# A change to a kernel

A Trainium2 kernel in raw Bass. Each change is traced through the code before it is run; then its result is given, and at the end why.

## The inputs

The reference program's inputs, by name, type and shape:

~~~text
x: float32 [3125, 64]
src: int32 [53125]
dst: int32 [53125]
edge_attr_16: float32 [53125, 16]
L0_gnn_W1: float32 [64, 64]
L0_gnn_b1: float32 [64]
L0_gnn_W2: float32 [64, 64]
L0_gnn_b2: float32 [64]
L0_gnn_gamma: float32 [64]
L0_gnn_beta: float32 [64]
L1_gnn_W1: float32 [64, 256]
L1_gnn_b1: float32 [256]
L1_gnn_W2: float32 [256, 256]
L1_gnn_b2: float32 [256]
L1_gnn_W3: float32 [256, 64]
L1_gnn_b3: float32 [64]
L2_gnn_enc_W: float32 [64, 64]
L2_gnn_enc_b: float32 [64]
L2_gnn_msg_W1: float32 [3, 144, 64]
L2_gnn_msg_b1: float32 [3, 64]
L2_gnn_msg_W2: float32 [3, 64, 64]
L2_gnn_msg_b2: float32 [3, 64]
L2_gnn_gru_Wih: float32 [3, 64, 192]
L2_gnn_gru_Whh: float32 [3, 64, 192]
L2_gnn_gru_bih: float32 [3, 192]
L2_gnn_gru_bhh: float32 [3, 192]
L2_gnn_ro_W1: float32 [64, 64]
L2_gnn_ro_b1: float32 [64]
L2_gnn_ro_W2: float32 [64, 64]
L2_gnn_ro_b2: float32 [64]
L3_gnn_W1: float32 [64, 64]
L3_gnn_a_src1: float32 [64]
L3_gnn_a_dst1: float32 [64]
L3_gnn_b1: float32 [64]
L3_gnn_W2: float32 [64, 64]
L3_gnn_a_src2: float32 [64]
L3_gnn_a_dst2: float32 [64]
L3_gnn_b2: float32 [64]
~~~

## The kernel

This version passes the check below. Parts that the changes do not touch are left out, as marked.

~~~python
from contextlib import ExitStack
import concourse.bass as bass
from concourse import mybir
F32 = mybir.dt.float32
I32 = mybir.dt.int32
I16 = mybir.dt.int16
BF16 = mybir.dt.bfloat16
ALU = mybir.AluOpType
ACT = mybir.ActivationFunctionType
AX = mybir.AxisListType
P = 128
N, E, D = 3125, 53125, 64
NT = -(-N // P)
NP = NT * P
COLS, GROUPS = 8, 4
SPAN = COLS * GROUPS
L = -(-E // P)
L = -(-L // SPAN) * SPAN
EP = P * L
NG = L // COLS
TRIPS = L // SPAN
RING, QRING, ERING = 8, 4, 4
W = D + 1
WG = D + 2
HID = 256
EF = 16
CH = 512
NC = -(-NP // CH)
# ... lines 29 to 31 left out
NLAYER = 3
# ... lines 33 to 53 left out
    return not any(u in name for u in UNFILLED)
# ... lines 55 to 61 left out
for _name, _c in ORDER:
    if is_filled(_name):
        _count["P"] += 1
        FILLED_AT[_name, _c] = _count["P"]
# ... lines 66 to 74 stand in the diff
        out, n = [], 0
        for h in sorted(set(self.hot), reverse=True):
            js = [j for j in range(GROUPS) if self.hot[j] == h]
            out.append((h, js, n))
            n += h * len(js)
# ... lines 80 to 87 stand in the diff
BANKS_BEFORE = [sum(w.banks for w in PASSES[:k]) * TRIPS for k in range(len(PASSES) + 1)]
GATHERED = []
_seen = [0] * RING
for _k in range(len(PASSES)):
    for _g in range(NG):
# ... lines 93 to 100 stand in the diff
    return (k * NG + g) // RING
# ... lines 102 to 105 left out
class Chain:
    def __init__(self, eng, sem):
        self.eng, self.sem, self.n = eng, sem, 0
    def link(self, ins):
        ins.then_inc(self.sem, 1)
        self.n += 1
        self.eng.wait_ge(self.sem, self.n)
# ... lines 113 to 116 left out
def build(nc, a, out):
    with ExitStack() as ctx:
        ctx.enter_context(nc.allow_non_contiguous_dma(reason="a few columns of one value per partition"))
        def sb(name, shape, dt=F32):
            return ctx.enter_context(nc.sbuf_tensor(name, shape, dt))
        def sem(name):
            return ctx.enter_context(nc.semaphore(name))
        def dram(name, shape, dt=F32):
            return nc.dram_tensor(name, shape, dt, kind="Internal").ap()
        tab = [dram(f"tab{k}", (NP, WG if k >= 5 else D)) for k in range(7)]
        qtab = [dram(f"qtab{l}", (NP, D)) for l in range(NLAYER)]
        adtab = [dram(f"adtab{l}", (NP, 2)) for l in range(2)]
        q_at_start = dram("q_at_start", (EP, D))
        ad_at_start = dram("ad_at_start", (EP, 2))
# ... lines 131 to 136 stand in the diff
        FM = [big[:, PLACE[k] * NP:(PLACE[k] + 1) * NP] for k in range(8)]
        spans = sb("spans", [P, NP])
        src_i = sb("src_i", [P, L], I32)
        dst_f = sb("dst_f", [P, L + 1])
        same = sb("same", [P, L])
        pen = sb("pen", [P, L])
        running_max = sb("running_max", [P, L + 1])
        ad_e = sb("ad_e", [P, L, 2])
        xN = sb("xN", [P, NT, D])
        yN = sb("yN", [P, NT, W])
# ... lines 147 to 153 stand in the diff
        zero_row = sb("zero_row", [P, WG])
        opener = sb("opener", [P, 256 + 3 * WG], BF16)
        q_row = sb("q_row", [P, NLAYER, D])
        ad_row = sb("ad_row", [P, 2, 2])
        ident = sb("ident", [P, P])
        ones = sb("ones", [P, 1])
        node_i = sb("node_i", [P, NT], I32)
        node_f = sb("node_f", [P, NT])
        edge_row = sb("edge_row", [P, NT])
        count = sb("count", [P, NT])
        first = sb("first", [P, NT])
# ... lines 165 to 175 left out
        tail = sb("tail", [P, 2])
# ... lines 177 to 186 left out
        pair = sb("pair", [P, 2, 2, COLS])
# ... lines 188 to 203 left out
        c1 = sb("c1", [P, 4])
# ... lines 205 to 211 stand in the diff
        w_n = sb("w_n", [P, NLAYER, P])
        b_z, b_r = sb("b_z", [P, NLAYER, 2]), sb("b_r", [P, NLAYER, 2])
        b_n = sb("b_n", [P, NLAYER, 2])
        ro1, ro2, c_ro = sb("ro1", [P, D]), sb("ro2", [D, D]), sb("c_ro", [D, 2])
        gw = sb("gw", [D, 2, D])
# ... lines 217 to 230 stand in the diff
        dst_tail = ad_e[:].rearrange("p l o -> p (l o)")[:, 0:14].bitcast(I32)
        ps = ctx.enter_context(nc.psum_tensor("ps", [P, 8, 512], F32))
        src_in, edges_in, x_in, weights_in = sem("src_in"), sem("edges_in"), sem("x_in"), sem("weights_in")
        hot_src_in, hot_src_made, hot_src_out = sem("hot_src_in"), sem("hot_src_made"), sem("hot_src_out")
        consts_made = sem("consts_made")
        zero_made, zeros_out = sem("zero_made"), sem("zeros_out")
        rows_ready, rows_in, rows_used = sem("rows_ready"), sem("rows_in"), sem("rows_used")
        first_ready, first_out, first_in = sem("first_ready"), sem("first_out"), sem("first_in")
        prep_done = sem("prep_done")
        pens_ready, pens_turned = sem("pens_ready"), sem("pens_turned")
        lasts_ready, lasts_turned = sem("lasts_ready"), sem("lasts_turned")
        filled, done_a, done_v = sem("filled"), sem("done_a"), sem("done_v")
        vchain = sem("vchain")
# ... lines 244 to 249 stand in the diff
        q_in = [sem(f"q_in{s}") for s in range(QRING)]
        ef_in = [sem(f"ef_in{s}") for s in range(ERING)]
        edge_product, edge_added = sem("edge_product"), sem("edge_added")
        edge_summed, clipped = sem("edge_summed"), sem("clipped")
        summed = sem("summed")
        gap_ready, weighted = sem("gap_ready"), sem("weighted")
        sums_in = [sem(f"sums_in{c}") for c in range(NC)]
        table_out, qtable_out = sem("table_out"), sem("qtable_out")
        q_scattered, q_row_in = sem("q_scattered"), sem("q_row_in")
# ... lines 259 to 265 left out
        OPEN = 8
        def done(name, c):
            return (done_a if WHO[name] == "A" else done_v), DONE_AT[name, c]
        src_d, dst_d, x_d, ef_d = a["src"], a["dst"], a["x"], a["edge_attr_16"]
        FILL = lambda name, c: (filled, FILLED_AT[name, c])
        STATE = FM[1][D:P]
        pq = FM[6].rearrange("p (t d) -> p t d", t=NT)
        def chunk_of(table, c):
            return table.rearrange("(t p) d -> p t d", p=P)[:, tiles(c).start:tiles(c).stop]
        def chunk(x, c, width=D):
            return x[:, tiles(c).start:tiles(c).stop, 0:width]
        def rows_of(k, g):
            return ringG[:, slot_of(k, g), 0:COLS * PASSES[k].width]
# ... lines 279 to 286 stand in the diff
        ad_g = ad_at_start.rearrange("(p l) d -> p (l d)", p=P)
        wih, whh = (a[f"L2_gnn_gru_W{n}"].rearrange("l k n -> k l n") for n in ("ih", "hh"))
        bih, bhh = (a[f"L2_gnn_gru_b{n}"].rearrange("l (g d) -> d l g", g=3) for n in ("ih", "hh"))
        weight_loads = [
# ... lines 291 to 297 left out
            (c13[:], a["L1_gnn_b3"].unsqueeze(1)),
# ... lines 299 to 306 stand in the diff
            (w_rz[D:P, :, 0:D], whh[:, :, D:2 * D]), (w_rz[D:P, :, D:P], whh[:, :, 0:D]),
            (w_n[0:D, :, 0:D], wih[:, :, 2 * D:]), (w_n[D:P, :, D:P], whh[:, :, 2 * D:]),
            (b_r[D:P, :, 0], bih[:, :, 0]), (b_r[D:P, :, 1], bhh[:, :, 0]),
            (b_z[0:D, :, 0], bih[:, :, 1]), (b_z[0:D, :, 1], bhh[:, :, 1]),
            (b_n[D:P, :, 0], bih[:, :, 2]), (b_n[D:P, :, 1], bhh[:, :, 2]),
            (ro1[D:P], a["L2_gnn_ro_W1"]), (ro2[:], a["L2_gnn_ro_W2"]),
# ... lines 313 to 324 stand in the diff
            sp.dma_start(src_i[:], src_d).then_inc(src_in, 16)
            for n in range(len(HOT_SETS)):
                sp.dma_start(hot_stage[n][:], a[f"hot_src{n}"]).then_inc(hot_src_in, 16)
            sp.dma_start(dst_i, dst_d[:, 0:L - 14]).then_inc(edges_in, 16)
            sp.dma_start(dst_tail, dst_d[:, L - 14:L]).then_inc(edges_in, 16)
            sp.dma_start(beside_i[1:P, 0:1], dst_d[0:P - 1, L - 1:L]).then_inc(edges_in, 16)
# ... lines 331 to 334 left out
            def load_sources(k, i):
# ... lines 336 to 349 stand in the diff
                    sp.wait_ge(edge_summed, l * NG + g - QRING + 2)
                sp.dma_start(ringQ[:, g % QRING, :], q_g[:, g * COLS * D:(g + 1) * COLS * D]
                             ).then_inc(q_in[g % QRING], 16)
            def store_sums(k, g):
                w = PASSES[k].width
                sp.wait_ge(summed, k * NG + g + 1)
                sp.dma_start((sums_g if w == D else sums_wg)[:, g * COLS * w:(g + 1) * COLS * w], rows_of(k, g)
                             ).then_inc(slot_open[slot_of(k, g)], 16)
            def trip(k, i, l=None):
                if i == 0:
                    load_sources(k, 2)
                if i + 3 < TRIPS:
                    load_sources(k, i + 3)
                for j in range(GROUPS):
                    g = i * GROUPS + j
                    if l is not None:
                        if g + ERING < NG:
                            load_edges(l, g + ERING)
                        if g + QRING - 1 < NG and g:
                            load_starts(l, g + QRING - 1)
                    store_sums(k, g)
# ... lines 371 to 381 stand in the diff
            sp.wait_ge(first_out, 32)
            sp.dma_start(nxt[:], first_d[1:NP + 1].rearrange("(t p) o -> p (t o)", p=P)).then_inc(first_in, 16)
# ... lines 384 to 397 stand in the diff
                    load_edges(l, g)
                for c in range(NC):
                    sp.wait_ge(*done(f"pq{l}", c))
                    sp.dma_start(chunk_of(tab[2 + l], c), chunk(pq, c)).then_inc(table_out, 16)
                    sp.dma_start(chunk_of(qtab[l], c), chunk(pq, c, 2 * D)[:, :, D:]).then_inc(qtable_out, 16)
                sp.wait_ge(q_scattered, 16 * NT * (l + 1))
# ... lines 404 to 427 left out
        def _(pool):
# ... lines 429 to 483 left out
            for l in range(2):
# ... lines 485 to 490 left out
                pool.wait_ge(adtab_out, 16 * NC * (l + 1))
# ... lines 492 to 495 left out
        def _(act):
            def evict(k, i):
# ... lines 498 to 508 stand in the diff
                act.wait_ge(edge_summed, l * NG + g + 1)
                nc.scalar.activation(rows_of(2 + l, g), rows_of(2 + l, g), ACT.Relu).then_inc(clipped, 1)
            def weigh(l, g):
                act.wait_ge(gap_ready, l * NG + g + 1)
                nc.scalar.activation(expo[:, g % 2], pair[:, g % 2], ACT.Exp).then_inc(weighted, 1)
                act.wait_ge(weighted, (l * NG + g) * (COLS + 2) + 1)
                rows = rows_of(5 + l, g).rearrange("p (u d) -> p u d", d=WG)
                at = g * COLS + 1
                nc.scalar.copy(rows[:, :, 0], running_max[:, at:at + COLS]).then_inc(weighted, 1)
                for u in range(COLS):
# ... lines 519 to 524 stand in the diff
                        g = i * GROUPS + j
                        if k == 0:
                            zero_starts(g)
                        elif 2 <= k < 5:
# ... lines 529 to 536 stand in the diff
# ... lines 537 to 541 left out
            def bank(c, lo=0, hi=D):
# ... lines 543 to 612 left out
        def _(v):
# ... lines 614 to 635 left out
            def start_piece(k, i, q):
                way, m = PASSES[k], k * TRIPS + i
                if q == 0:
                    v.wait_ge(src_hot_in[m % 2], 16 * (m // 2 + 1))
                if i == 0:
                    if q == 0 and k:
                        v.wait_ge(bank_done, BANKS_BEFORE[k])
                elif q < len(TILES) - 1:
                    v.wait_ge(hot_used, (len(TILES) - 1) * (m - 1) + q + 1)
# ... lines 645 to 655 stand in the diff
                    start_piece(k, i, q)
                    for x in range(len(TILES[q])):
                        make_tile(k, i, q, x)
            def take_products(k, i):
                way, m, first_g = PASSES[k], k * TRIPS + i, i * GROUPS
                part, w, s0 = parts_of(way), way.width, slot_of(k, first_g)
                v.wait_ge(evicted, OPEN + BANKS_BEFORE[k] + (i + 1) * way.banks)
                link(v.tensor_tensor(part[:, :, 1], part[:, :, 1], part[:, :, 2], ALU.add))
                if stores_before(k, first_g):
# ... lines 665 to 671 stand in the diff
                v.sem_inc(parts_used, 1)
# ... lines 673 to 680 left out
            def pooled_trip(k, i):
                take_products(k, i)
                ahead = i + 2 if i + 2 < TRIPS else None
                for j in range(GROUPS):
                    g = i * GROUPS + j
                    s = slot_of(k, g)
                    rows = rows_of(k, g)
                    v.wait_ge(gathered[s], 16 * GATHERED[k * NG + g])
                    for u in range(COLS):
                        if u == 0:
                            if g:
                                v.wait_ge(summed, k * NG + g)
                        else:
                            v.wait_ge(vchain, row_done)
                        ins = running(k, g, u, rows, before_of(k, g))
                        if u < COLS - 1:
                            row_done = chain.mark(ins)
                        else:
                            ins.then_inc(summed, 1)
                        if ahead is not None:
                            if u == 1:
                                start_piece(k, ahead, j)
                            if u:
                                make_tile(k, ahead, j, u - 1)
            def message_trip(l, i):
# ... lines 706 to 708 left out
                for j in range(GROUPS):
                    g = i * GROUPS + j
                    s = slot_of(k, g)
                    rows, q = rows_of(k, g), ringQ[:, g % QRING, :]
# ... lines 713 to 724 stand in the diff
                        if x < COLS and after is not None:
# ... lines 726 to 818 left out
            def message_table(l):
                def go(c):
                    v.wait_ge(*FILL(f"pq{l}", c))
                    return v.tensor_tensor(chunk(pq, c, P), banked(c, P), b_pq[:, l, :].unsqueeze(1).to_broadcast(
# ... lines 823 to 828 stand in the diff
# ... lines 829 to 831 left out
            link(v.memset(running_max[:, 0:1], -BIG))
# ... lines 833 to 838 stand in the diff
            v.wait_ge(edges_in, 6 * 16)
            link(v.tensor_copy(dst_f[:, 0:L - 14], dst_i))
# ... lines 841 to 843 left out
            link(v.tensor_copy(tail[:], tail_i[:]))
# ... lines 845 to 881 stand in the diff
            link(v.tensor_scalar(no_edge[:], has[:], BIG, -BIG, ALU.mult, ALU.add))
            link(v.tensor_scalar(tmp[:], nxt[:], -1.0 - EP, None, ALU.add))
            link(v.tensor_tensor(tmp[:], tmp[:], has[:], ALU.mult))
            link(v.tensor_scalar(tmp[:], tmp[:], float(EP), None, ALU.add))
            link(v.tensor_copy(end_i[:], tmp[:]))
# ... lines 887 to 899 stand in the diff
# ... lines 900 to 922 left out
            v.tensor_tensor(bn[:, 7:8], c0[:, 3:4], bn[:, 6:7], ALU.subtract).then_inc(bn_scale_ready, 1)
            run_wave("gin0_end", {"l0_back": back("l0_back"), "l0_norm": norm("l0", xN)})
            split_table(1, xN[:])
            make_unit(1, 0)
# ... lines 927 to 932 stand in the diff
# ... lines 933 to 1041 left out
        def _(pe):
# ... lines 1043 to 1070 left out
            def product(pairs, rows=D):
                def go(c):
                    n = cols(c)
                    for q, (wt, x) in enumerate(pairs):
                        mm = pe.matmul(ps[0:rows, c, 0:n.stop - n.start], wt, x[:, n], start=(q == 0),
# ... lines 1076 to 1078 left out
            def node_product(x, wt, width):
                def go(c):
                    for j, t in enumerate(tiles(c)):
                        mm = pe.matmul(ps[:, c, j * P:j * P + width], x[:, t * P:(t + 1) * P], wt, start=True,
# ... lines 1083 to 1155 stand in the diff
                "l1_w1a": product([(w11[:, 0:P], FM[0][0:D])], P), "l1_w1b": product([(w11[:, P:HID], FM[0][0:D])], P),
# ... lines 1157 to 1159 left out
                "l2_T": turn(xN), "enc": product([(enc_w[:], FM[0][0:D])], P),
# ... lines 1161 to 1166 stand in the diff
                        f"agg{l}": product([(w_m2[:, l, :], FM[0][0:W])]),
# ... lines 1168 to 1171 left out
                if l < NLAYER - 1:
                    work[f"pq{l + 1}"] = node_product(STATE, w_pq[D:P, l + 1, :], 2 * D)
                run_wave(f"gru{l}", work)
# ... lines 1175 to 1183 stand in the diff
                pe.transpose(ps[:, 7, 0:1], car_row[:, 1, :], ones[0:1, :]).then_inc(carries_turned, 1)
# ... lines 1185 to 1200 left out
    for n, hot in enumerate(HOT_SETS):
# ... lines 1202 to 1211 left out
~~~

## The check

Each version is built for the chip and then run in the instruction-level simulator with its race detector on. The run must end, and the outputs must be finite and agree with the reference within bounds. A version can fail by a data race, a semaphore race, a deadlock, NaN or inf, wrong values, a read of memory that it has not written, or a refusal by the build. The simulator fills memory that was never written with NaN and refuses most reads of bytes that still belong to an earlier tile. The race detector takes semaphore waits and drains, with what follows from them, as order. Queue order serves between TensorE's matmuls and transposes, except in the row-tile case below; on another engine it does not order a compute instruction's write after an earlier compute instruction's read, whatever the distance. It also counts as data races, when nothing orders them, two engines on one PSUM bank and 32-partition quadrant, reads included; two matmuls from different row tiles of one tiling mode into one bank and quadrant; and two Pool instructions in which different Q7 cores both read or both write the same 16 partitions, the cores being counted from each operand's start partition. A wait on an engine's compute instruction covers its earlier compute instructions. Most reads of SBUF or PSUM bytes last written under another tensor's name are refused, padding included.

## Change 1, to the kernel above

~~~diff
--- before.py
+++ after.py
@@ -66,9 +66,13 @@
     _count[WHO[_name]] += 1
     DONE_AT[_name, _c] = _count[WHO[_name]]
 class Pass:
-    def __init__(self, k, hot, width=D):
-        self.k, self.hot, self.width, self.u = k, hot, width, sum(hot)
+    def __init__(self, k, hot, width=D, lent=(0, 0, 0, 0)):
+        self.k, self.hot, self.width, self.u, self.lent = k, hot, width, sum(hot), lent
         self.banks = -(-self.u // 2)
+    def mine(self, q):
+        return TILES[q][:len(TILES[q]) - self.lent[q]]
+    def theirs(self, q):
+        return TILES[q][len(TILES[q]) - self.lent[q]:]
     def cold(self, j):
         return COLS - self.hot[j]
     def places(self):
@@ -80,8 +84,10 @@
         return out
     def columns(self):
         return [j * COLS + COLS - h + x for h, js, _ in self.places() for j in js for x in range(h)]
-GIN_HOT, MSG_HOT, GAT_HOT = (3, 2, 3, 2), (2, 2, 2, 2), (3, 2, 3, 2)
-PASSES = ([Pass(k, GIN_HOT) for k in range(2)] + [Pass(2 + l, MSG_HOT) for l in range(NLAYER)]
+TILES = [range(0, 7), range(7, 13), range(13, 19), range(19, NT)]
+FIRST_HOT, GIN_HOT, MSG_HOT, GAT_HOT = (3, 2, 3, 2), (3, 3, 3, 2), (3, 2, 3, 2), (3, 3, 3, 2)
+LENT = (2, 2, 1, 1)
+PASSES = ([Pass(0, FIRST_HOT), Pass(1, GIN_HOT)] + [Pass(2 + l, MSG_HOT, lent=LENT) for l in range(NLAYER)]
           + [Pass(5 + l, GAT_HOT, WG) for l in range(2)])
 HOT_SETS = sorted({way.hot for way in PASSES}, reverse=True)
 UMAX = max(way.u for way in PASSES)
@@ -93,8 +99,13 @@
         _s = (_k * NG + _g) % RING
         _seen[_s] += PASSES[_k].cold(_g % GROUPS)
         GATHERED.append(_seen[_s])
-TILES = [range(0, 7), range(7, 13), range(13, 19), range(19, NT)]
-AHEAD = 2
+AHEAD = 3
+EDGE_OPEN, EBANK = 1, 5
+COMBOS = [(0, 0), (0, 1), (0, 2), (1, 0), (1, 1), (1, 2), (2, 0), (2, 1)]
+EIGHTH = L * EF // 8
+FAR = 3
+COUNTED = [range(n * 5, n * 5 + 5) for n in range(5)]
+FIRST_AT = 9
 def slot_of(k, g):
     return (k * NG + g) % RING
 def stores_before(k, g):
@@ -131,6 +142,7 @@
         sums = dram("sums", (EP + 1, D))
         sums_w = dram("sums_w", (EP + 1, WG))
         first_d = dram("first_d", (NP + 1, 1))
+        ef_mix = dram("ef_mix", (len(COMBOS) * EF, L * P), BF16)
         hot_src = [dram(f"hot_src{n}", (TRIPS, sum(hot) * P), I16) for n, hot in enumerate(HOT_SETS)]
         big = sb("big", [P, 8 * NP])
         PLACE = {0: 0, 2: 1, 3: 2, 4: 3, 5: 4, 7: 5, 6: 6, 1: 7}
@@ -147,7 +159,7 @@
         gN = sb("gN", [P, NT, WG])
         ringG = sb("ringG", [P, RING, COLS * WG])
         ringQ = sb("ringQ", [P, QRING, COLS * D])
-        ringE = sb("ringE", [64, ERING // 2, COLS * P])
+        ringE = sb("ringE", [P, ERING, COLS * P], BF16)
         src_hot_b = sb("src_hot_b", [P, UMAX * P], I16)
         hot_stage = [sb(f"hot_stage{n}", [P, TRIPS * sum(hot)], I32) for n, hot in enumerate(HOT_SETS)]
         hot_stage_h = [sb(f"hot_stage_h{n}", [P, TRIPS * sum(hot)], I16) for n, hot in enumerate(HOT_SETS)]
@@ -205,7 +217,10 @@
         c13 = sb("c13", [D, 1])
         enc_w, enc_b = sb("enc_w", [D, P]), sb("enc_b", [P, 1])
         w_pq = sb("w_pq", [P, NLAYER, 2 * D])
-        w_e = sb("w_e", [64, NLAYER, D])
+        w_e = sb("w_e", [P, NLAYER * D])
+        w_e_parts = sb("w_e_parts", [P, 3, NLAYER * D], BF16)
+        w_e_mix = sb("w_e_mix", [P, NLAYER * D], BF16)
+        node_minus = sb("node_minus", [P, NT])
         b_pq = sb("b_pq", [P, NLAYER, 2 * D])
         w_m2 = sb("w_m2", [W, NLAYER, D])
         w_rz = sb("w_rz", [P, NLAYER, P])
@@ -217,14 +232,26 @@
         g_src, g_dst, g_b = sb("g_src", [P, 2, D]), sb("g_dst", [P, 2, D]), sb("g_b", [P, 2, D])
         def split_of(way):
             return FM[7].bitcast(BF16)[:, 0:NT * 3 * way.width].rearrange("p (t j) -> p t j", t=NT)
+        beyond = big[:, 6 * NP:8 * NP]
         def hot_of(way):
-            return big[:, 0:5 * NP].bitcast(BF16)[:, 0:NT * way.u * P].rearrange("p (t e) -> p t e", t=NT)
-        def beside_hot(way):
-            return FM[5] if 2 <= way.k < 5 else ringQ[:].rearrange("p s n -> p (s n)")
+            size = way.u * P
+            fit = min(NT, 5 * NP * 2 // size)
+            near = big[:, 0:5 * NP].bitcast(BF16)[:, 0:fit * size].rearrange("p (t e) -> p t e", t=fit)
+            far = beyond.bitcast(BF16)[:, 0:FAR * size].rearrange("p (t e) -> p t e", t=FAR)
+            return [near[:, t] if t < fit else far[:, t - fit] for t in range(NT)]
         def parts_of(way):
-            return beside_hot(way)[:, 0:way.u * 3 * way.width].rearrange("p (u k d) -> p u k d", k=3, d=way.width)
+            if way.k == 0:
+                home = ringQ[:].rearrange("p s n -> p (s n)")
+            elif 2 <= way.k < 5:
+                home = FM[6]
+            else:
+                home = beyond[:, FAR * UMAX * P // 2:]
+            return home[:, 0:way.u * 3 * way.width].rearrange("p (u k d) -> p u k d", k=3, d=way.width)
         def rest_of(way):
-            return beside_hot(way)[:, 0:NT * way.width].rearrange("p (t d) -> p t d", d=way.width)
+            home = yN[:].rearrange("p t d -> p (t d)") if 2 <= way.k < 5 else ringQ[:].rearrange("p s n -> p (s n)")
+            return home[:, 0:NT * way.width].rearrange("p (t d) -> p t d", d=way.width)
+        ef_raw = [ringQ[:].rearrange("p s n -> p (s n)")[:, n * EIGHTH:(n + 1) * EIGHTH] for n in range(2)]
+        ef_parts = ringE[:].rearrange("p s n -> p (s n)")[:, 0:3 * EIGHTH].rearrange("p (k n) -> p k n", k=3)
         src_hot = [FM[7][:, 2496:2496 + UMAX * P // 2].bitcast(I16), src_hot_b[:]]
         zeros = gN[:].rearrange("p t d -> p (t d)")[:, 0:2 * L]
         dst_i = gN[:].rearrange("p t d -> p (t d)")[:, 2 * L:3 * L - 14].bitcast(I32)
@@ -244,6 +271,9 @@
         split_ready = sem("split_ready")
         src_hot_in = [sem(f"src_hot_in{s}") for s in range(2)]
         hot_ready, hot_used = sem("hot_ready"), sem("hot_used")
+        gap_made, lent_ready = sem("gap_made"), sem("lent_ready")
+        ef_raw_in, ef_split, ef_mix_out = [sem(f"ef_raw_in{n}") for n in range(2)], sem("ef_split"), sem("ef_mix_out")
+        w_e_split, w_e_in = sem("w_e_split"), sem("w_e_in")
         bank_done, evicted, parts_used = sem("bank_done"), sem("evicted"), sem("parts_used")
         gathered = [sem(f"gathered{s}") for s in range(RING)]
         slot_open = [sem(f"slot_open{s}") for s in range(RING)]
@@ -279,8 +309,9 @@
         def last_row_of(k):
             w = PASSES[k].width
             return rows_of(k, NG - 1)[:, (COLS - 1) * w:]
-        def e_rows(s):
-            return slice(32 * (s % 2), 32 * (s % 2) + EF), s // 2
+        ef_raw_d = ef_d.rearrange("f (h x) -> (f h) x", h=8)
+        def ef_mix_d(k):
+            return ef_mix[k * EF:(k + 1) * EF].rearrange("f (h x) -> (f h) x", h=8)
         sums_g = sums[0:EP].rearrange("(p l) d -> p (l d)", p=P)
         sums_wg = sums_w[0:EP].rearrange("(p l) d -> p (l d)", p=P)
         q_g = q_at_start.rearrange("(p l) d -> p (l d)", p=P)
@@ -299,8 +330,6 @@
             (enc_w[:, D:P], a["L2_gnn_enc_W"]), (enc_b[D:P], a["L2_gnn_enc_b"].unsqueeze(1)),
             (w_pq[D:P, :, 0:D], a["L2_gnn_msg_W1"][:, 0:D, :].rearrange("l k n -> k l n")),
             (w_pq[D:P, :, D:2 * D], a["L2_gnn_msg_W1"][:, D:2 * D, :].rearrange("l k n -> k l n")),
-            (w_e[0:EF], a["L2_gnn_msg_W1"][:, 2 * D:, :].rearrange("l k n -> k l n")),
-            (w_e[32:32 + EF], a["L2_gnn_msg_W1"][:, 2 * D:, :].rearrange("l k n -> k l n")),
             (w_m2[0:D], a["L2_gnn_msg_W2"].rearrange("l k n -> k l n")),
             (w_m2[D:W], a["L2_gnn_msg_b2"].unsqueeze(0)),
             (w_rz[0:D, :, 0:D], wih[:, :, D:2 * D]), (w_rz[0:D, :, D:P], wih[:, :, 0:D]),
@@ -313,12 +342,18 @@
             (c_ro[:, 0:1], a["L2_gnn_ro_b1"].unsqueeze(1)), (c_ro[:, 1:2], a["L2_gnn_ro_b2"].unsqueeze(1)),
             (b_pq[:, :, D:2 * D], a["L2_gnn_msg_b1"].partition_broadcast(P)),
         ]
+        for n in range(len(COMBOS)):
+            weight_loads.append((w_e[n * EF:(n + 1) * EF].rearrange("k (l n) -> k l n", l=NLAYER),
+                                 a["L2_gnn_msg_W1"][:, 2 * D:, :].rearrange("l k n -> k l n")))
         for l in range(2):
             weight_loads += [
                 (gw[:, l, :], a[f"L3_gnn_W{l + 1}"]),
                 (g_src[:, l, :], a[f"L3_gnn_a_src{l + 1}"].partition_broadcast(P)),
                 (g_dst[:, l, :], a[f"L3_gnn_a_dst{l + 1}"].partition_broadcast(P)),
                 (g_b[:, l, :], a[f"L3_gnn_b{l + 1}"].partition_broadcast(P))]
+        def lent_by(m):
+            return len(TILES) * sum(any(PASSES[n // TRIPS].lent) for n in range(m + 1)) if any(
+                PASSES[m // TRIPS].lent) else 0
         block = ctx.enter_context(nc.Block())
         @block.sync
         def _(sp):
@@ -336,14 +371,15 @@
                 m, way = k * TRIPS + i, PASSES[k]
                 if m >= 2:
                     sp.wait_ge(hot_ready, len(TILES) * (m - 1))
+                    if lent_by(m - 2):
+                        sp.wait_ge(lent_ready, lent_by(m - 2))
                 sp.dma_start(src_hot[m % 2][:, 0:way.u * P],
                              hot_src[HOT_SETS.index(way.hot)][i:i + 1].rearrange("o e -> (o e)").partition_broadcast(P)
                              ).then_inc(src_hot_in[m % 2], 16)
             def load_edges(l, g):
                 if g >= ERING:
                     sp.wait_ge(edge_product, l * NG + g - ERING + 1)
-                lanes, half = e_rows(g % ERING)
-                sp.dma_start(ringE[lanes, half, :], ef_d[:, g * COLS * P:(g + 1) * COLS * P]
+                sp.dma_start(ringE[:, g % ERING, :], ef_mix[:, g * COLS * P:(g + 1) * COLS * P]
                              ).then_inc(ef_in[g % ERING], 16)
             def load_starts(l, g):
                 if g >= QRING:
@@ -371,11 +407,20 @@
             def next_sources(k):
                 load_sources(k, 0)
                 load_sources(k, 1)
+            def load_features(n):
+                if n >= 2:
+                    sp.wait_ge(ef_split, n - 1)
+                sp.dma_start(ef_raw[n % 2], ef_raw_d[:, n * EIGHTH:(n + 1) * EIGHTH]).then_inc(ef_raw_in[n % 2], 16)
+            def store_features(n):
+                sp.wait_ge(ef_split, n + 1)
+                for k, (x, _) in enumerate(COMBOS):
+                    sp.dma_start(ef_mix_d(k)[:, n * EIGHTH:(n + 1) * EIGHTH], ef_parts[:, x]).then_inc(ef_mix_out, 16)
             sp.wait_ge(hot_src_out, 16 * len(HOT_SETS))
             next_sources(0)
             for dst, s in weight_loads:
                 sp.dma_start(dst, s).then_inc(weights_in, 16)
-            trip(0, 0)
+            for i in range(FIRST_AT + 1):
+                trip(0, i)
             sp.wait_ge(first_ready, 1)
             sp.dma_start(first_d[0:NP].rearrange("(t p) o -> p (t o)", p=P), first[:]).then_inc(first_out, 16)
             sp.dma_start(first_d[NP:NP + 1], tail[P - 1:P, 1:2]).then_inc(first_out, 16)
@@ -384,14 +429,25 @@
             row = first_d.rearrange("n o -> (n o)")
             sp.dma_start(FM[1], row[0:NP].partition_broadcast(P)).then_inc(first_in, 16)
             sp.dma_start(FM[6], row[1:NP + 1].partition_broadcast(P)).then_inc(first_in, 16)
-            for i in range(1, TRIPS):
+            for i in range(FIRST_AT + 1, TRIPS):
                 trip(0, i)
+            sp.wait_ge(w_e_split, 1)
+            for k, (_, y) in enumerate(COMBOS):
+                sp.dma_start(w_e_mix[k * EF:(k + 1) * EF], w_e_parts[k * EF:(k + 1) * EF, y]).then_inc(w_e_in, 16)
             next_sources(1)
             for c in range(NC):
                 sp.wait_ge(*done("l0_norm", c))
                 sp.dma_start(chunk_of(tab[1], c), chunk(xN, c)).then_inc(table_out, 16)
+            sp.wait_ge(split_ready, 2)
+            load_features(0)
+            load_features(1)
             for i in range(TRIPS):
                 trip(1, i)
+                if i < 8:
+                    store_features(i)
+                    if i + 2 < 8:
+                        load_features(i + 2)
+            sp.wait_ge(ef_mix_out, 16 * 8 * len(COMBOS))
             for l in range(NLAYER):
                 next_sources(2 + l)
                 for g in range(ERING):
@@ -498,11 +554,37 @@
                 way, m = PASSES[k], k * TRIPS + i
                 if m:
                     act.wait_ge(parts_used, m)
+                if i == 0 and 2 <= k < 5:
+                    act.wait_ge(q_scattered, 16 * NT * (k - 1))
+                    act.wait_ge(qtable_out, 16 * NC * (k - 1))
+                    act.wait_ge(table_out, 16 * NC * k)
                 for b in range(way.banks):
+                    n = min(2, way.u - 2 * b)
                     act.wait_ge(bank_done, BANKS_BEFORE[k] + i * way.banks + b + 1)
-                    nc.scalar.copy(parts_of(way)[:, 2 * b:2 * b + 2].rearrange("p u k d -> p u (k d)"),
-                                   ps[:, b, :].rearrange("p (u x) -> p u x", u=2)[:, :, 0:3 * way.width]
+                    nc.scalar.copy(parts_of(way)[:, 2 * b:2 * b + n].rearrange("p u k d -> p u (k d)"),
+                                   ps[:, b, :].rearrange("p (u x) -> p u x", u=2)[:, 0:n, 0:3 * way.width]
                                    ).then_inc(evicted, 1)
+            gaps_made = [0]
+            def make_lent(k, i, q):
+                way, m = PASSES[k], k * TRIPS + i
+                if q == 0:
+                    act.wait_ge(src_hot_in[m % 2], 16 * (m // 2 + 1))
+                if i == 0:
+                    if q == 0:
+                        act.wait_ge(bank_done, BANKS_BEFORE[k])
+                        act.wait_ge(*done(f"pq{k - 2}", NC - 1))
+                elif q < len(TILES) - 1:
+                    act.wait_ge(hot_used, (len(TILES) - 1) * (m - 1) + q + 1)
+                else:
+                    act.wait_ge(bank_done, BANKS_BEFORE[k] + i * way.banks)
+                for t in way.theirs(q):
+                    nc.scalar.activation(hot_of(way)[t], src_hot[m % 2][:, 0:way.u * P], ACT.Abs,
+                                         bias=node_minus[:, t:t + 1]).then_inc(gap_made, 1)
+                for t in way.theirs(q):
+                    gaps_made[0] += 1
+                    act.wait_ge(gap_made, gaps_made[0])
+                    ins = nc.scalar.activation(hot_of(way)[t], hot_of(way)[t], ACT.Relu, bias=ones[:, 0:1], scale=-1.0)
+                ins.then_inc(lent_ready, 1)
             def zero_starts(g):
                 act.dma_start(q_g[:, g * ZERO_W:(g + 1) * ZERO_W], zeros[:, 0:ZERO_W]).then_inc(zeros_out, 16)
             def clip(l, g):
@@ -519,6 +601,11 @@
                     nc.scalar.activation(rows[:, u, 1:WG], rows[:, u, 1:WG], ACT.Copy, scale=expo[:, g % 2, 1, u:u + 1]
                                          ).then_inc(weighted, 1)
             def act_pass(k):
+                lent = any(PASSES[k].lent)
+                if lent:
+                    for i in range(2):
+                        for q in range(len(TILES)):
+                            make_lent(k, i, q)
                 evict(k, 0)
                 for i in range(TRIPS):
                     for j in range(GROUPS):
@@ -529,8 +616,10 @@
                             clip(k - 2, g)
                         elif k >= 5:
                             weigh(k - 5, g)
-                        if j == 1 and i + 1 < TRIPS:
+                        if j == (GROUPS - 1 if lent else 1) and i + 1 < TRIPS:
                             evict(k, i + 1)
+                        if lent and i + 2 < TRIPS:
+                            make_lent(k, i + 2, j)
             def drain(out_ap, in_ap, fn, bias=0.0):
                 return nc.scalar.activation(out_ap, in_ap, fn, bias=bias)
             def run_wave(phase, work):
@@ -645,11 +734,12 @@
                 else:
                     v.wait_ge(bank_done, BANKS_BEFORE[k] + i * way.banks)
             def make_tile(k, i, q, x):
-                if x < len(TILES[q]):
-                    way, m, t = PASSES[k], k * TRIPS + i, TILES[q][x]
-                    ins = v.tensor_scalar(hot_of(way)[:, t], src_hot[m % 2][:, 0:way.u * P], node_f[:, t:t + 1], None,
+                way, m = PASSES[k], k * TRIPS + i
+                if x < len(way.mine(q)):
+                    t = way.mine(q)[x]
+                    ins = v.tensor_scalar(hot_of(way)[t], src_hot[m % 2][:, 0:way.u * P], node_f[:, t:t + 1], None,
                                           ALU.is_equal)
-                    if x == len(TILES[q]) - 1:
+                    if x == len(way.mine(q)) - 1:
                         ins.then_inc(hot_ready, 1)
             def make_unit(k, i):
                 for q in range(len(TILES)):
@@ -665,7 +755,7 @@
                     for s in range(s0, s0 + GROUPS):
                         v.wait_ge(slot_open[s], 16 * stores_before(k, first_g))
                 for h, js, n in way.places():
-                    step = js[1] - js[0]
+                    step = js[1] - js[0] if len(js) > 1 else 1
                     to = ringG[:, s0 + js[0]:s0 + js[-1] + 1:step, (COLS - h) * w:COLS * w]
                     both, lead = (part[:, n:n + h * len(js), x].rearrange("p (j h) d -> p j h d", h=h) for x in (1, 0))
                     link(v.tensor_tensor(to.rearrange("p j (h d) -> p j h d", d=w), both, lead, ALU.add))
@@ -713,12 +803,12 @@
                     after = ringQ[:, (g + 1) % QRING, :] if g + 1 < NG else None
                     v.wait_ge(gathered[s], 16 * GATHERED[k * NG + g])
                     v.wait_ge(edge_product, l * NG + g + 1)
-                    v.tensor_tensor(rows, rows, ps[:, 6 + g % 2, :], ALU.add).then_inc(edge_added, 1)
+                    v.tensor_tensor(rows, rows, ps[:, EBANK + g % 3, :], ALU.add).then_inc(edge_added, 1)
                     if after is not None:
                         v.wait_ge(q_in[(g + 1) % QRING], 16 * (l * (NG // QRING) + (g + 1) // QRING + 1))
                     if ahead is not None:
                         start_piece(k, ahead, j)
-                    v.wait_ge(edge_added, l * NG + g + 1)
+                    v.wait_ge(edge_added, EDGE_OPEN + l * NG + g + 1)
                     v.tensor_tensor(rows, rows, q, ALU.add).then_inc(edge_summed, 1)
                     row_done = q_done = None
                     for x in range(COLS + AHEAD):
@@ -823,6 +913,7 @@
                         [P, len(tiles(c)), P]), ALU.add)
                 return go
             v.memset(zeros, 0.0).then_inc(zero_made, 1)
+            v.sem_inc(edge_added, EDGE_OPEN)
             link(v.memset(zero_row[:], 0.0))
             link(v.memset(opener[:], 0.0))
             link(v.memset(b_pq[:, :, 0:D], 0.0))
@@ -833,6 +924,7 @@
             link(v.memset(pen_row[:], -BIG))
             v.wait_ge(consts_made, 7)
             link(v.tensor_copy(node_f[:], node_i[:]))
+            link(v.tensor_scalar(node_minus[:], node_f[:], -1.0, None, ALU.mult))
             v.wait_ge(x_in, 16)
             split_table(0, xN[:])
             make_unit(0, 0)
@@ -845,37 +937,52 @@
             link(v.tensor_copy(beside[:], beside_i[:]))
             link(v.tensor_tensor(same[:, 0:1], dst_f[:, 0:1], beside[:, 0:1], ALU.is_equal))
             link(v.tensor_tensor(same[:, 1:L], dst_f[:, 1:L], dst_f[:, 0:L - 1], ALU.is_equal))
+            make_unit(0, 1)
+            pooled_trip(0, 0)
             link(v.tensor_scalar(pen[:], same[:], BIG, -BIG, ALU.mult, ALU.add))
             link(v.tensor_copy(FM[6], FM[1].bitcast(I32)))
+            pooled_trip(0, 1)
             link(v.tensor_copy(below[:, 0:1], dst_f[:, 0:1]))
             link(v.memset(below[0:1, 0:1], -1.0))
             link(v.tensor_scalar(tmp[:, 0:1], beside[:, 1:2], 0.0, BIG, ALU.is_lt, ALU.mult))
             link(v.tensor_tensor(below[:, 1:2], beside[:, 1:2], tmp[:, 0:1], ALU.add))
             link(v.tensor_scalar(spans[:], FM[6], below[:, 0:1], None, ALU.is_gt))
+            pooled_trip(0, 2)
             link(v.tensor_scalar(FM[1], FM[6], below[:, 1:2], None, ALU.is_gt))
             v.tensor_tensor(spans[:], spans[:], FM[1], ALU.subtract).then_inc(rows_ready, 1)
+            pooled_trip(0, 3)
             link(v.tensor_tensor(flag[:, 0:1], beside[:, 0:1], dst_f[:, 0:1], ALU.is_equal))
             link(v.tensor_tensor(flag[:, 1:2], beside[:, 1:2], dst_f[:, L - 1:L], ALU.is_equal))
             link(v.tensor_tensor(flag[:, 2:3], dst_f[:, 0:1], dst_f[:, L - 1:L], ALU.is_equal))
             link(v.tensor_tensor(flag[:, 3:4], flag[:, 0:1], flag[:, 1:2], ALU.mult))
             link(v.tensor_tensor(flag[:, 3:4], flag[:, 3:4], flag[:, 2:3], ALU.mult))
             v.tensor_scalar(flag[:, 4:5], flag[:, 3:4], BIG, -BIG, ALU.mult, ALU.add).then_inc(pens_ready, 1)
-            make_unit(0, 1)
-            pooled_trip(0, 0)
-            for t in range(NT):
-                v.wait_ge(rows_in, t + 1)
-                bank = 5 + t % 3
-                link(v.tensor_scalar(running_max[:, 1:L + 1], ps[:, bank, 0:L], node_f[:, t:t + 1], 0.0, ALU.is_lt, ALU.add,
-                                     accum_out=count[:, t:t + 1]))
-                v.tensor_copy(edge_row[:, t:t + 1], ps[:, bank, L:L + 1]).then_inc(rows_used, 1)
-            v.wait_ge(rows_used, NT)
-            v.scalar_tensor_tensor(first[:], edge_row[:], float(L), count[:], ALU.mult, ALU.add).then_inc(first_ready, 1)
+            pooled_trip(0, 4)
+            for n, batch in enumerate(COUNTED):
+                for t in batch:
+                    v.wait_ge(rows_in, t + 1)
+                    bank = 5 + t % 3
+                    link(v.tensor_scalar(running_max[:, 1:L + 1], ps[:, bank, 0:L], node_f[:, t:t + 1], 0.0, ALU.is_lt,
+                                         ALU.add, accum_out=count[:, t:t + 1]))
+                    v.tensor_copy(edge_row[:, t:t + 1], ps[:, bank, L:L + 1]).then_inc(rows_used, 1)
+                if n == len(COUNTED) - 1:
+                    v.wait_ge(rows_used, NT)
+                    v.scalar_tensor_tensor(first[:], edge_row[:], float(L), count[:], ALU.mult, ALU.add
+                                           ).then_inc(first_ready, 1)
+                pooled_trip(0, 5 + n)
             v.wait_ge(pens_turned, 1)
             link(v.tensor_copy(pen_row[:, 0:P], ps[0:1, 7, 0:P]))
             v.tensor_scalar(last_row[:], pen_row[:, 1:P + 1], -1.0, None, ALU.is_lt).then_inc(lasts_ready, 1)
             v.wait_ge(lasts_turned, 1)
             link(v.tensor_copy(last_of[:], ps[:, 7, 0:1]))
-            pooled_trip(0, 1)
+            v.wait_ge(weights_in, 16 * len(weight_loads))
+            link(v.tensor_tensor(b_z[0:D, :, 0], b_z[0:D, :, 0], b_z[0:D, :, 1], ALU.add))
+            link(v.tensor_tensor(b_r[D:P, :, 0], b_r[D:P, :, 0], b_r[D:P, :, 1], ALU.add))
+            link(v.tensor_copy(w_e_parts[:, 0], w_e[:]))
+            link(v.tensor_tensor(w_e[:], w_e[:], w_e_parts[:, 0], ALU.subtract))
+            link(v.tensor_copy(w_e_parts[:, 1], w_e[:]))
+            v.tensor_tensor(w_e_parts[:, 2], w_e[:], w_e_parts[:, 1], ALU.subtract).then_inc(w_e_split, 1)
+            pooled_trip(0, 10)
             v.wait_ge(first_in, 48)
             link(v.tensor_tensor(has[:], nxt[:], first[:], ALU.is_gt))
             link(v.tensor_tensor(deg[:], nxt[:], first[:], ALU.subtract))
@@ -887,13 +994,10 @@
             link(v.tensor_scalar(tmp[:], has[:], float(-SKIP), float(SKIP), ALU.mult, ALU.add))
             link(v.tensor_tensor(tmp[:], tmp[:], first[:], ALU.add))
             link(v.tensor_copy(start_i[:], tmp[:]))
+            pooled_trip(0, 11)
             link(v.tensor_scalar(FM[1], FM[1], tail[:, 0:1], None, ALU.is_le))
-            link(v.scalar_tensor_tensor(spans[:], FM[6], tail[:, 1:2], FM[1], ALU.is_gt, ALU.mult))
-            v.wait_ge(weights_in, 16 * len(weight_loads))
-            link(v.tensor_tensor(b_z[0:D, :, 0], b_z[0:D, :, 0], b_z[0:D, :, 1], ALU.add))
-            v.tensor_tensor(b_r[D:P, :, 0], b_r[D:P, :, 0], b_r[D:P, :, 1], ALU.add).then_inc(prep_done, 1)
-            for i in range(2, TRIPS):
-                pooled_trip(0, i)
+            v.scalar_tensor_tensor(spans[:], FM[6], tail[:, 1:2], FM[1], ALU.is_gt, ALU.mult).then_inc(prep_done, 1)
+            pooled_trip(0, 12)
             def chunk_stats(c):
                 v.wait_ge(*done("l0_w2", c))
                 n = slice(c * CH, min(N, (c + 1) * CH))
@@ -927,6 +1031,15 @@
             make_unit(1, 1)
             for i in range(TRIPS):
                 pooled_trip(1, i)
+                if i < 8:
+                    raw = ef_raw[i % 2]
+                    v.wait_ge(ef_raw_in[i % 2], 16 * (i // 2 + 1))
+                    if i:
+                        v.wait_ge(ef_mix_out, 16 * len(COMBOS) * i)
+                    link(v.tensor_copy(ef_parts[:, 0], raw))
+                    link(v.tensor_tensor(raw, raw, ef_parts[:, 0], ALU.subtract))
+                    link(v.tensor_copy(ef_parts[:, 1], raw))
+                    v.tensor_tensor(ef_parts[:, 2], raw, ef_parts[:, 1], ALU.subtract).then_inc(ef_split, 1)
             v.wait_ge(table_out, 16 * NC)
             run_wave("gin1", {"l1_carry": node_sums("l1_carry", 1, add_x), "l1_back": back("l1_back"),
                               "l1_norm": norm("l1", xN), "pq0": message_table(0)})
@@ -1083,73 +1196,88 @@
                                        stop=True)
                     return mm
                 return go
-            def fetch_piece(k, i, q, first):
+            def fetch_piece(k, at, q, first):
                 way = PASSES[k]
-                hot, split = hot_of(way), split_of(way)
-                pe.wait_ge(hot_ready, i * len(TILES) + (k * TRIPS * len(TILES) + q + 1))
+                hot, split, n = hot_of(way), split_of(way), 3 * PASSES[k].width
+                pe.wait_ge(hot_ready, at(len(TILES), k * TRIPS * len(TILES) + q + 1))
+                if way.lent[q]:
+                    pe.wait_ge(lent_ready, at(len(TILES), (k - 2) * TRIPS * len(TILES) + q + 1))
                 for t in TILES[q]:
                     for u in range(way.u):
-                        b, at = u // 2, u % 2 * 256
-                        if t == 0 and at == 0 and not first:
-                            pe.wait_ge(evicted, i * way.banks + (OPEN + BANKS_BEFORE[k] - way.banks + b + 1))
-                        opens, n = t == 0 and at == 0, 3 * way.width
-                        mm = pe.matmul(ps[:, b, 0:256 + n] if opens else ps[:, b, at:at + n],
-                                       hot[:, t, u * P:(u + 1) * P], opener[:, 0:256 + n] if opens else split[:, t],
-                                       start=opens, stop=(t == NT - 1 and at > 0))
-                        if t == NT - 1 and at:
+                        b, to = u // 2, u % 2 * 256
+                        pair, closes = 2 * b + 1 < way.u, u % 2 or u == way.u - 1
+                        if t == 0 and to == 0 and not first:
+                            pe.wait_ge(evicted, at(way.banks, OPEN + BANKS_BEFORE[k] - way.banks + b + 1))
+                        opens = t == 0 and to == 0
+                        wide = opens and pair
+                        mm = pe.matmul(ps[:, b, 0:256 + n] if wide else ps[:, b, to:to + n],
+                                       hot[t][:, u * P:(u + 1) * P], opener[:, 0:256 + n] if wide else split[:, t],
+                                       start=opens, stop=bool(t == NT - 1 and closes))
+                        if t == NT - 1 and closes:
                             mm.then_inc(bank_done, 1)
                 if q < len(TILES) - 1:
                     mm.then_inc(hot_used, 1)
-            def fetch_unit(k, i, first=False):
+            def fixed(i):
+                return lambda times, plus: i * times + plus
+            def looped(i, step=1, plus_i=0):
+                return lambda times, plus: i * (times * step) + (times * plus_i + plus)
+            def fetch_unit(k, at, first=False):
                 for q in range(len(TILES)):
-                    fetch_piece(k, i, q, first)
-            def edge_products(l, g, s, waits):
-                lanes, half = e_rows(s)
-                pe.wait_ge(ef_in[s], waits[0])
-                if waits[1] is not None:
-                    pe.wait_ge(edge_added, waits[1])
+                    fetch_piece(k, at, q, first)
+            def edge_products(l, s, bank, loaded, added):
+                pe.wait_ge(ef_in[s], loaded)
+                if added is not None:
+                    pe.wait_ge(edge_added, added)
                 for u in range(COLS):
-                    mm = pe.matmul(ps[:, 6 + s % 2, u * D:(u + 1) * D], ringE[lanes, half, u * P:(u + 1) * P],
-                                   w_e[lanes, l, :], start=True, stop=True)
+                    mm = pe.matmul(ps[:, EBANK + bank, u * D:(u + 1) * D], ringE[:, s, u * P:(u + 1) * P],
+                                   w_e_mix[:, l * D:(l + 1) * D], start=True, stop=True)
                 mm.then_inc(edge_product, 1)
             def message_pass(l):
                 k, loads = 2 + l, l * (NG // ERING)
+                def single(g):
+                    edge_products(l, g % ERING, g % 3, 16 * (loads + g // ERING + 1),
+                                  EDGE_OPEN + l * NG + g - 2 if l * NG + g > 2 else None)
                 for g in range(2):
-                    edge_products(l, g, g, (16 * (loads + 1), None))
-                fetch_unit(k, 0, True)
-                with pe.Fori(1, TRIPS) as i:
-                    for q in range(len(TILES)):
-                        fetch_piece(k, i, q, False)
-                        s = (q + 2) % ERING
-                        edge_products(l, None, s, (i * 16 + 16 * (loads + (q + 2) // ERING),
-                                                   i * GROUPS + (l * NG + q + 1 - GROUPS)))
+                    single(g)
+                fetch_unit(k, fixed(0), True)
+                with pe.Fori(0, (TRIPS - 1) // 3) as r:
+                    for x in range(3):
+                        at = looped(r, 3, x + 1)
+                        for q in range(len(TILES)):
+                            fetch_piece(k, at, q, False)
+                            g = 4 * x + q + 2
+                            edge_products(l, g % ERING, g % 3, r * 48 + 16 * (loads + g // ERING + 1),
+                                          r * 12 + (EDGE_OPEN + l * NG + g - 2))
                 for g in range(NG - 2, NG):
-                    edge_products(l, g, g % ERING, (16 * (loads + g // ERING + 1), l * NG + g - 1))
+                    single(g)
             pe.wait_ge(split_ready, 1)
-            fetch_unit(0, 0, True)
-            fetch_unit(0, 1)
+            fetch_unit(0, fixed(0), True)
+            with pe.Fori(1, 5) as i:
+                fetch_unit(0, looped(i))
             pe.wait_ge(rows_ready, 1)
-            for t in range(NT):
-                if t >= 3:
-                    pe.wait_ge(rows_used, t - 2)
-                pe.matmul(ps[:, 5 + t % 3, 0:L + 1], spans[:, t * P:(t + 1) * P], dst_f[:], start=True, stop=True
-                          ).then_inc(rows_in, 1)
+            for n, batch in enumerate(COUNTED):
+                for t in batch:
+                    if t >= 3:
+                        pe.wait_ge(rows_used, t - 2)
+                    pe.matmul(ps[:, 5 + t % 3, 0:L + 1], spans[:, t * P:(t + 1) * P], dst_f[:], start=True, stop=True
+                              ).then_inc(rows_in, 1)
+                fetch_unit(0, fixed(5 + n))
             pe.wait_ge(rows_used, NT)
             pe.wait_ge(pens_ready, 1)
             pe.transpose(ps[0:1, 7, 0:P], flag[:, 4:5], ident[:]).then_inc(pens_turned, 1)
             pe.wait_ge(lasts_ready, 1)
             pe.transpose(ps[:, 7, 0:1], last_row[:], ones[0:1, :]).then_inc(lasts_turned, 1)
-            with pe.Fori(2, TRIPS) as i:
-                fetch_unit(0, i)
+            with pe.Fori(10, TRIPS) as i:
+                fetch_unit(0, looped(i))
             pe.wait_ge(weights_in, 16 * len(weight_loads))
             pe.wait_ge(summed, NG)
             run_wave("gin0", {"l0_carry": carries(last_row_of(0)), "l0_T": turn(yN),
                               "l0_w1": product([(w01[:], FM[0][0:D])]), "l0_w2": product([(w02[:], FM[1][0:D])])})
             run_wave("gin0_end", {"l0_back": turn_back(FM[1])})
             pe.wait_ge(split_ready, 2)
-            fetch_unit(1, 0, True)
+            fetch_unit(1, fixed(0), True)
             with pe.Fori(1, TRIPS) as i:
-                fetch_unit(1, i)
+                fetch_unit(1, looped(i))
             pe.wait_ge(summed, 2 * NG)
             run_wave("gin1", {
                 "l1_carry": carries(last_row_of(1)), "l1_T": turn(yN),
@@ -1161,6 +1289,8 @@
                 "pq0": node_product(STATE, w_pq[D:P, 0, :], 2 * D)})
             for l in range(NLAYER):
                 pe.wait_ge(split_ready, 3 + l)
+                if l == 0:
+                    pe.wait_ge(w_e_in, 16 * len(COMBOS))
                 message_pass(l)
                 pe.wait_ge(summed, (3 + l) * NG)
                 work = {f"carry{l}": carries(last_row_of(2 + l)), f"T{l}": turn(yN, W),
@@ -1175,9 +1305,9 @@
             for l in range(2):
                 k = 5 + l
                 pe.wait_ge(split_ready, k + 1)
-                fetch_unit(k, 0, True)
+                fetch_unit(k, fixed(0), True)
                 with pe.Fori(1, TRIPS) as i:
-                    fetch_unit(k, i)
+                    fetch_unit(k, looped(i))
                 pe.wait_ge(maxima_ready, l + 1)
                 pe.transpose(ps[0:1, 7, 0:P], running_max[:, L:L + 1], ident[:]).then_inc(maxima_turned, 1)
                 pe.wait_ge(carries_ready, l + 1)
~~~

### Trace

1. The diff in order.
 - `Pass` gains `lent`, `mine` and `theirs`. Hot sets become u=10 (pass 0), 11 (pass 1), 10 (messages) and 11 (GAT).
 - `EDGE_OPEN`, `EBANK=5`, `COMBOS`, `EIGHTH`, `FAR`, `COUNTED` and `FIRST_AT=9` are new.
 - `ef_mix` (DRAM), bf16 `ringE`, `w_e*` and `node_minus` are new or reshaped.
 - `hot_of`, `parts_of` and `rest_of` move; `ef_raw` lies in `ringQ`, `ef_parts` in `ringE`.
 - New semaphores: `gap_made`, `lent_ready`, `ef_*`, `w_e_*`.
 - Sync loads w_e eight times, runs `trip(0, 0..9)` before `first_ready`, and stores features during pass 1.
 - Scalar gets `make_lent` and new waits in `evict`.
 - Vector scatters the preparation among pooled trips of pass 0 and splits the features in pass 1.
 - Tensor gets three edge banks, odd u, and counting batches between units of pass 0.

2. Constants. NT=25, NP=3200, L=416, NG=52, TRIPS=13, NC=7, four tile pieces. Pass 0 has 5 banks, passes 1, 5 and 6 have 6, passes 2 to 4 have 5.

3. Do the hot tiles fit? For u=11 a tile is 1408 bf16, so `fit` = 32000//1408 = 22, and 3 lie in `beyond`, matching `FAR=3`. Parts begin at float 3·704 = 2112 and need 2112 (D) or 2178 (WG) of the 4288 left. For u=10 `fit` is 25, so pass 0 leaves FM[1] and FM[6] alone. Parts of pass 0 take 1920 of `ringQ`'s 2048 floats. `src_hot[0]` ends at 2496+704 = 3200, exactly the end of FM[7]. The sizes hold.

4. Space. `ringE` stays at 8192 bytes per partition. The new weight tiles, `node_minus`, the wider `src_hot_b` and the stages add roughly 2 KB. The total cannot be formed from the printed lines.

5. Do the edge products respect three banks? Product g waits for `EDGE_OPEN + l*NG + g - 2`, which means adds through g-3 are done, and g-3 is the last user of bank `g % 3`. In the loop 12r+g keeps both residues mod 3 and mod 4. At r=0, g=2, l=0 the wait is 1, met by `v.sem_inc(edge_added, EDGE_OPEN)`. At a new layer g=0 shares bank 5 with the old g=51, but PE has passed `summed` for the whole layer, which Vector raises after that add. Closed.

6. Feature split in pass 1. `load_features(n)` waits for `ef_split` n-1, so raw n-2 has been consumed. Vector waits for `ef_mix_out` 128·i before overwriting `ef_parts`, and exactly 8·i stores exist by then, each raising 16. The Trainium skill on DMA says only the full increment means that data has landed, and these waits ask for the full count. Sync waits for all 64 stores before `load_edges`. Closed.

7. Message parts in FM[6], which holds pq. `evict` at i=0 waits for `q_scattered` 400·(k-1), `qtable_out` 112·(k-1) and `table_out` 112·k. For k=2 the table count is tab[1] plus tab[2], 224. Closed for the printed readers.

8. Counting batches on PE in pass 0. The order is `fetch_unit(0, fixed(0), True)`, then `with pe.Fori(1, 5)` for units 1 to 4 (the end is exclusive, as `Fori(1, TRIPS)` shows), then `wait_ge(rows_ready, 1)`. For n=0, t=0..4 come next:
 `if t >= 3: pe.wait_ge(rows_used, t - 2)`
 and only then `fetch_unit(0, fixed(5 + n))`, unit 5.
 So t=3 requires `rows_used` ≥ 1 before unit 5 can start.

9. Where does Vector raise `rows_used`? In the printed code only in its counting loop, after `pooled_trip(0, 4)`. The final `v.wait_ge(rows_used, NT)` agrees with 25 increments and none in advance. `rows_ready` itself is raised before `pooled_trip(0, 3)`.

10. What does `pooled_trip(0, 4)` need? `ahead` = 6. At j=0, u=1 it runs `start_piece(0, 6, 0)`, with m=6. After the `src_hot_in` wait, i is nonzero and q < 3, giving
 `v.wait_ge(hot_used, (len(TILES) - 1) * (m - 1) + q + 1)` = 3·5+0+1 = 16.
 PE raises `hot_used` three times per unit, at q=0, 1, 2. Units 0 to 4 give 15. The sixteenth comes from unit 5, piece 0.

11. Do earlier trips get that far? Trip 0 builds unit 2 and needs unit 1 used. Trip 1 needs unit 2, trip 2 needs unit 3. Trip 3 builds unit 5 and needs `hot_used` 13 to 15, unit 4; its last piece waits for the banks of units 0 to 4, 25. PE does unit 4 before its counting, with unit 4's tiles made in trip 2 and unit 3 evicted once `parts_used` reaches 3. Trips 0 to 3 therefore complete, and trip 4 can take unit 4's products.

12. The two streams meet. Vector is in trip 4 at `hot_used` ≥ 16 with the value 15. PE has issued t=0, 1 and 2 and stands at `rows_used` ≥ 1 with the value 0. Could PE pass? Its wait precedes unit 5 in its own stream. Could Vector count first? Counting follows trip 4 in its own stream. The tile store has one copy per tile (`hot_of(way)[t]`), so the `hot_used` wait really names unit 5. No other printed engine raises either semaphore.

13. Is this inherited? In the old order PE did units 0 and 1 before counting, and Vector ran only `pooled_trip(0, 0)`, which needs unit 1, before it. Unit i+1 was always ahead of the counting. The new order breaks this by one unit: trips through 4 need unit 5, while only units through 4 precede the batch. A batch of five over three banks makes the block real; the first three matmuls alone would have gone through.

14. Sync and `first_ready`. `trip(0, 0..9)` precedes the wait, and Vector would raise `first_ready` before trip 9, so that placement is consistent. It is never reached.

15. Lent tiles. `gap_made` counts each Abs before its Relu; |s-t| then 1-|.| gives a one-hot for integers. `lent_ready` rises four times per unit, and PE's wait with (k-2)·13·4+q+1 agrees. These come later than the stall.

16. Weighing. The cycle of steps 8 to 12 involves fixed counts on two in-order streams, so it holds on every schedule, in pass 0 before any output. Unseen consumers of `prep_done` or FM[1] in GAT are lesser doubts and come later. The forecast is a hang: Vector waiting for `hot_used` 16, PE for `rows_used` 1.

Verdict before the run: it deadlocks (chance of passing: 3 in 100).

### Result

The version deadlocked.

~~~text
DeadlockException: Deadlock detected!
simulate(): machine quiescent with 30 timeline(s) still parked — deadlock:
  core 0 I-14237: parked on SemWait { wait: SyncWait { sync_type: semaphore, id: 129, ant_name: Some("hot_used"), wait_mode: sem_ge_imm, wait_value: Some(16), wait_reg: None }, receive_overhead_ns: 7 }
  core 0 I-163: parked on SemWait { wait: SyncWait { sync_type: semaphore, id: 169, ant_name: Some("summed"), wait_mode: sem_ge_imm, wait_value: Some(17), wait_reg: None }, receive_overhead_ns: 0 }
  core 0 I-2338: parked on SemWait { wait: SyncWait { sync_type: semaphore, id: 169, ant_name: Some("summed"), wait_mode: sem_ge_imm, wait_value: Some(17), wait_reg: None }, receive_overhead_ns: 8 }
[cut]
~~~

## Trying a fix

Steps 8 to 12 found this: `hot_used` 16 is Vector's wait in `pooled_trip(0, 4)`, and `summed` 17 is that trip's unfinished first group; the cut hides PE's `rows_used` wait. Unit 5 must precede the first batch, shifting later units and the final loop by one.

~~~diff
--- before.py
+++ after.py
@@ -1253,5 +1253,5 @@
             pe.wait_ge(split_ready, 1)
             fetch_unit(0, fixed(0), True)
-            with pe.Fori(1, 5) as i:
+            with pe.Fori(1, 6) as i:
                 fetch_unit(0, looped(i))
             pe.wait_ge(rows_ready, 1)
@@ -1262,5 +1262,5 @@
                     pe.matmul(ps[:, 5 + t % 3, 0:L + 1], spans[:, t * P:(t + 1) * P], dst_f[:], start=True, stop=True
                               ).then_inc(rows_in, 1)
-                fetch_unit(0, fixed(5 + n))
+                fetch_unit(0, fixed(6 + n))
             pe.wait_ge(rows_used, NT)
             pe.wait_ge(pens_ready, 1)
@@ -1268,5 +1268,5 @@
             pe.wait_ge(lasts_ready, 1)
             pe.transpose(ps[:, 7, 0:1], last_row[:], ones[0:1, :]).then_inc(lasts_turned, 1)
-            with pe.Fori(10, TRIPS) as i:
+            with pe.Fori(11, TRIPS) as i:
                 fetch_unit(0, looped(i))
             pe.wait_ge(weights_in, 16 * len(weight_loads))
~~~

Trip 4 now finds unit 5 used, and batch n precedes unit 6+n, which trip 5+n needs. Unit 10 precedes the transposes, so trip 9 finishes before `pens_turned`; units 11 and 12 follow. The 13 units remain, and pass 0 leaves banks 5 to 7 to counting. The left-out consumers of `prep_done` and the untested later passes may still hide a race or a space fault. Chance of passing: 77 in 100.

The patched version passed the check.

The run confirms that the three hunks together cure the deadlock in the simulator; the patched version was not run on a chip. No semaphore or wait is added. One more unit now stands before the first counting batch on Tensor, and each of the five batches is still followed by one unit. The try's clause on trip 9 holds for Vector's wait only: Tensor's transpose that raises `pens_turned` may run before trip 9 has ended. What unit 10 has to precede is Tensor's wait for `lasts_ready`, which Vector raises after trip 9. No hunk was tested alone. Moving Vector's batches one trip earlier, so that batch n precedes trip 4+n, is another place to mend, untested; the lines that raise `lasts_ready` would then have to move ahead of trip 9 as well, because Tensor would still wait for it before unit 10.

## Why change 1 failed

The rule comes from the code: a trip's look-ahead needs the next unit used, so on Tensor that unit has to stand before any wait on work that Vector does after the trip. Before the change, units 0 and 1 preceded the counting and one trip did. The Trainium skill's architecture page has each engine follow its own instruction stream, synchronised only through semaphores, so a chip would hang too; not run.

The trace in hindsight. Steps 8 to 12 decided it and hold when recounted; the message bears out step 11, that trips 0 to 3 completed. Step 4 left the space total unformed; the version was built and ran, so that doubt is settled. The closures of steps 5, 6, 7 and 15 concern later phases that the failing run never reached; the patched version keeps those lines and passed the check. The doubts in step 16 about consumers of `prep_done` and FM[1] rested on left-out lines, and that pass answers them for the simulator only.

To carry over. When work on one engine is moved between the trips of a pipelined loop, recount for each trip the highest unit its look-ahead waits for. Check that the partner engine issues that unit before any wait on moved work that comes after that trip.
